# A change to a kernel

A Trainium2 kernel in Tile for eight cores. Each change is traced through the code before it is run; then its result is given, and at the end why.

## The inputs

From the reference program:

~~~python
kernel_name = 'mk_flamingo_gated_d1_seqx_r4_0554d2'
~~~

The reference program's inputs, by name, type and shape, before any split over the cores:

~~~text
x: bfloat16 [8, 256, 256]
ctx_768: bfloat16 [8, 120, 192]
g_xattn: bfloat16 [1]
g_ffn: bfloat16 [1]
L0_xattn_Wq: bfloat16 [256, 512]
L0_xattn_Wk: bfloat16 [192, 512]
L0_xattn_Wv: bfloat16 [192, 512]
L0_xattn_Wout: bfloat16 [512, 256]
L0_xattn_bout: bfloat16 [256]
L0_ffn_gate_w: bfloat16 [256, 8]
L0_ffn_w_gate: bfloat16 [8, 256, 512]
L0_ffn_w_up: bfloat16 [8, 256, 512]
L0_ffn_w_down: bfloat16 [8, 512, 256]
L0_ffn_ws_gate: bfloat16 [256, 512]
L0_ffn_ws_up: bfloat16 [256, 512]
L0_ffn_ws_down: bfloat16 [512, 256]
~~~

## The kernel

This version passes the check below.

~~~python
import concourse.bass as bass
from concourse import mybir
from concourse.libnrt import PhysicalAddress, get_dma_mask_from_physical, logical_to_physical_core_id
from concourse.masks import make_identity
F32 = mybir.dt.float32
BF16 = mybir.dt.bfloat16
ACT = mybir.ActivationFunctionType
ALU = mybir.AluOpType
AX = mybir.AxisListType
HEADS = 8
NCTX = 120
LN_EPS = 1e-5
TOPK_EPS = 1e-20
CAP = 128
def input_shard_spec():
    cores = ("core_a", "core_b", "hbm")
    return {"x": (cores, None, None), "ctx_768": (cores, None, None)}
def kernel(tc, ins, outs):
    nc = tc.nc
    out = outs[0]
    x = ins["x"]
    ctx = ins["ctx_768"]
    from contextlib import ExitStack
    with ExitStack() as es:
        cp = es.enter_context(tc.sbuf_pool(name="const", bufs=1))
        wp = es.enter_context(tc.sbuf_pool(name="work", bufs=1))
        hp = es.enter_context(tc.sbuf_pool(name="hid", bufs=3))
        pp = es.enter_context(tc.psum_pool(name="ps", bufs=6))
        yp = es.enter_context(tc.psum_pool(name="yps", bufs=1))
        def bank(dt=F32):
            n = 512 if dt == F32 else 1024
            return pp.tile([128, n], dt, name="bank", tag="bank")
        xs = cp.tile([128, 2, 256], BF16, name="xs")
        nc.sync.dma_start(out=xs[:], in_=x[0].rearrange("(p t) h -> p t h", t=2))
        cs = cp.tile([NCTX, 192], BF16, name="cs")
        nc.scalar.dma_start(out=cs[:], in_=ctx[0])
        wk = cp.tile([96, 2, 512], BF16, name="wk")
        nc.sync.dma_start(out=wk[:], in_=ins["L0_xattn_Wk"].rearrange("(p c) n -> p c n", c=2))
        wq = cp.tile([128, 2, 512], BF16, name="wq")
        nc.scalar.dma_start(out=wq[:], in_=ins["L0_xattn_Wq"].rearrange("(p c) n -> p c n", c=2))
        nc.scalar.preload_act_table_set("natural_log_exp_and_others")
        gx = cp.tile([128, 2], BF16, name="gx")
        nc.sync.dma_start(out=gx[:, 0:1], in_=ins["g_xattn"][:].partition_broadcast(128))
        nc.sync.dma_start(out=gx[:, 1:2], in_=ins["g_ffn"][:].partition_broadcast(128))
        wv = cp.tile([96, 2, 512], BF16, name="wv")
        nc.sync.dma_start(out=wv[:], in_=ins["L0_xattn_Wv"].rearrange("(p c) n -> p c n", c=2))
        bo = cp.tile([1, 256], BF16, name="bo")
        nc.sync.dma_start(out=bo[:], in_=ins["L0_xattn_bout"][:].unsqueeze(0))
        wo = cp.tile([128, 4, 256], BF16, name="wo")
        nc.sync.dma_start(out=wo[:], in_=ins["L0_xattn_Wout"].rearrange("(k p) n -> p k n", p=128))
        gw = cp.tile([128, 2, 8], BF16, name="gw")
        nc.sync.dma_start(out=gw[:], in_=ins["L0_ffn_gate_w"].rearrange("(p c) e -> p c e", c=2))
        WG, WU, WD = [], [], []
        srcs = [("L0_ffn_ws_gate", "L0_ffn_ws_up", "L0_ffn_ws_down", None)] + [
            ("L0_ffn_w_gate", "L0_ffn_w_up", "L0_ffn_w_down", e) for e in range(8)
        ]
        for i, (g, u, d, e) in enumerate(srcs):
            sel = (lambda n: ins[n] if e is None else ins[n][e])
            tg = cp.tile([128, 2, 512], BF16, name=f"wg{i}")
            nc.sync.dma_start(out=tg[:], in_=sel(g).rearrange("(p c) n -> p c n", c=2))
            tu = cp.tile([128, 2, 512], BF16, name=f"wu{i}")
            nc.sync.dma_start(out=tu[:], in_=sel(u).rearrange("(p c) n -> p c n", c=2))
            td = cp.tile([128, 4, 256], BF16, name=f"wd{i}")
            nc.sync.dma_start(out=td[:], in_=sel(d).rearrange("(p c) n -> p c n", c=4))
            WG.append(tg), WU.append(tu), WD.append(td)
        order = es.enter_context(ExitStack())
        order.enter_context(
            tc.manual_schedule(
                engines={mybir.EngineType.PE, mybir.EngineType.Activation, mybir.EngineType.DVE, mybir.EngineType.Pool}
            )
        )
        ident = cp.tile([128, 128], BF16, name="ident")
        make_identity(nc, ident[:])
        ones = cp.tile([128, 128], BF16, name="ones")
        nc.vector.memset(ones[:], 1.0)
        eps = cp.tile([128, 1], F32, name="eps")
        nc.vector.memset(eps[:], LN_EPS)
        kbd = cp.tile([128, 4, 2, NCTX], BF16, name="kbd")
        nc.vector.memset(kbd[:], 0.0)
        vx = cp.tile([NCTX, 8, 65], BF16, name="vx")
        nc.vector.memset(vx[:, :, 64:65], 1.0)
        upper = cp.tile([128, 128], BF16, name="upper")
        nc.gpsimd.memset(upper[:], 1.0)
        nc.gpsimd.affine_select(
            out=upper[:], in_=upper[:], compare_op=ALU.is_gt, fill=0.0, base=0, pattern=[[1, 128]], channel_multiplier=-1
        )
        ioti = cp.tile([128, 256], mybir.dt.int32, name="ioti")
        nc.gpsimd.iota(ioti[:], pattern=[[1, 256]], base=1, channel_multiplier=0)
        iot = cp.tile([128, 256], BF16, name="iot")
        nc.gpsimd.tensor_copy(iot[:], ioti[:])
        euler = cp.tile([128, 16], F32, name="euler")
        nc.gpsimd.memset(euler[:], 2.718281828459045)
        every = cp.tile([128, 7, 2, 256], BF16, name="every")
        nc.gpsimd.memset(every[:], 0.0)
        po = [yp.tile([128, 512], F32, name=f"po{t}", tag=f"yb{t}") for t in range(2)]
        def warm(n):
            for _ in range(n):
                nc.tensor.matmul(po[1][:, 256:384], ones[:], ones[:], start=True, stop=True, skip_group_check=True)
        warm(24)
        pc = bank(BF16)
        pcv = pc[:96, 0:240].rearrange("p (c n) -> p c n", c=2)
        for c in range(2):
            nc.tensor.transpose(pcv[:, c, :], cs[:, c::2], ident[:NCTX, :NCTX])
        st1 = wp.tile([128, 2, 6], F32, name="st1")
        mv1 = wp.tile([128, 2, 2], F32, name="mv1")
        rs1 = wp.tile([128, 2], F32, name="rs1")
        for t in range(2):
            nc.vector.bn_stats(out=st1[:, t, :], in_=xs[:, t, :])
        for t in range(2):
            nc.vector.bn_aggr(out=mv1[:, t, :], in_=st1[:, t, :])
        cT = cp.tile([96, 2, NCTX], BF16, name="cT")
        nc.vector.tensor_copy(cT[:], pcv)
        nc.scalar.activation(rs1[:], mv1[:, :, 1], ACT.Ln, bias=eps[:])
        nc.scalar.activation(rs1[:], rs1[:], ACT.Exp, scale=-0.5)
        xn = wp.tile([128, 2, 256], BF16, name="xn")
        for t in range(2):
            nc.vector.tensor_scalar(
                xn[:, t, :], xs[:, t, :], mv1[:, t, 0:1], rs1[:, t : t + 1], ALU.subtract, ALU.mult
            )
        warm(5)
        pks = [bank(), bank()]
        for m in range(4):
            pkv = pks[m // 2][:, 0:240].rearrange("p (m n) -> p m n", m=2)
            for c in range(2):
                nc.tensor.matmul(pkv[:, m % 2, :], wk[:, c, m * 128 : (m + 1) * 128], cT[:, c, :], start=(c == 0), stop=(c == 1))
        def kcopy(m2, eng):
            pkv = pks[m2][:, 0:240].rearrange("p (m n) -> p m n", m=2)
            eng(kbd[0:64, 2 * m2 : 2 * m2 + 2, 0, :], pkv[0:64])
            eng(kbd[64:128, 2 * m2 : 2 * m2 + 2, 1, :], pkv[64:128])
        kcopy(0, nc.scalar.copy)
        warm(2)
        xT = wp.tile([128, 2, 256], BF16, name="xT")
        pxs = [bank(BF16), bank(BF16)]
        for t in range(2):
            for c in range(2):
                nc.tensor.transpose(pxs[c][:, t * 128 : (t + 1) * 128], xn[:, t, c::2], ident[:])
        nc.vector.tensor_copy(xT[:, 0, :], pxs[0][:, 0:256])
        nc.scalar.copy(xT[:, 1, :], pxs[1][:, 0:256])
        kcopy(1, nc.vector.tensor_copy)
        qT = wp.tile([128, 4, 256], BF16, name="qT")
        pqs = [bank(), bank()]
        for k in range(4):
            for c in range(2):
                nc.tensor.matmul(
                    pqs[k // 2][:, (k % 2) * 256 : (k % 2 + 1) * 256], wq[:, c, k * 128 : (k + 1) * 128], xT[:, c, :],
                    start=(c == 0), stop=(c == 1),
                )
        for g in range(2):
            nc.scalar.mul(qT[:, 2 * g : 2 * g + 2, :], pqs[g][:].rearrange("p (m n) -> p m n", m=2), 0.125)
        tgc = wp.tile([128, 2], F32, name="tgc")
        tg2 = cp.tile([128, 2], F32, name="tg2")
        tgb = wp.tile([1, 256], BF16, name="tgb")
        nc.vector.tensor_scalar(tgc[:], gx[:], 30.0, -30.0, ALU.min, ALU.max)
        nc.scalar.activation(tgc[:], tgc[:], ACT.Exp, scale=2.0)
        nc.vector.tensor_scalar(tgc[:], tgc[:], 1.0, None, ALU.add)
        nc.vector.reciprocal(tgc[:], tgc[:])
        nc.vector.tensor_scalar(tg2[:], tgc[:], -2.0, 1.0, ALU.mult, ALU.add)
        negm = wp.tile([128, 2, 8], BF16, name="negm")
        eT = wp.tile([NCTX, 2, 8, 128], BF16, name="eT")
        att = wp.tile([128, 2, 512], BF16, name="att")
        rsum = wp.tile([128, 2, 8], F32, name="rsum")
        aT = wp.tile([128, 2, 4, 128], BF16, name="aT")
        pst, pav, pat = {}, {}, {}
        def maxes(t, g):
            psim = bank()
            for pr in range(2):
                k = g * 2 + pr
                nc.tensor.matmul(
                    psim[:, pr * 240 : (pr + 1) * 240], qT[:, k, t * 128 : (t + 1) * 128],
                    kbd[:, k].rearrange("p a n -> p (a n)"), start=True, stop=True,
                )
            nc.vector.tensor_reduce(
                out=negm[:, t, g * 4 : g * 4 + 4], in_=psim[:, 0:480].rearrange("p (h n) -> p h n", h=4),
                axis=AX.X, op=ALU.max, negate=True,
            )
        def sims(t, g):
            pst[t, g] = bank()
            for j in range(4):
                k, a = g * 2 + j // 2, j % 2
                nc.tensor.matmul(
                    pst[t, g][:NCTX, j * 128 : (j + 1) * 128], kbd[:, k, a, :], qT[:, k, t * 128 : (t + 1) * 128],
                    start=(j == 0), stop=False, skip_group_check=True,
                )
        def exps(t, g):
            for j in range(4):
                h = g * 4 + j
                nc.tensor.matmul(
                    pst[t, g][:NCTX, j * 128 : (j + 1) * 128], negm[:, t, h : h + 1].to_broadcast([128, NCTX]), ident[:],
                    start=False, stop=(j == 3), skip_group_check=True,
                )
            nc.scalar.activation(
                eT[:, t, g * 4 : g * 4 + 4, :], pst[t, g][:NCTX, :].rearrange("p (h n) -> p h n", h=4), ACT.Exp
            )
        def av(t, g):
            pav[t, g] = bank()
            for j in range(4):
                h = g * 4 + j
                nc.tensor.matmul(pav[t, g][:, j * 65 : (j + 1) * 65], eT[:, t, h, :], vx[:, h, :], start=True, stop=True)
        def norm(t, g):
            v = pav[t, g][:, 0:260].rearrange("p (h d) -> p h d", h=4)
            r = rsum[:, t, g * 4 : g * 4 + 4]
            nc.vector.reciprocal(r, v[:, :, 64])
            nc.vector.tensor_tensor(
                att[:, t, g * 256 : (g + 1) * 256].rearrange("p (h d) -> p h d", h=4),
                v[:, :, 0:64], r.unsqueeze(2).to_broadcast([128, 4, 64]), ALU.mult,
            )
        def att_t(t, g):
            pat[t, g] = bank(BF16)
            for k in range(2):
                kk = 2 * g + k
                nc.tensor.transpose(pat[t, g][:, k * 128 : (k + 1) * 128], att[:, t, kk * 128 : (kk + 1) * 128], ident[:])
        def att_copy(t, g, eng):
            eng(aT[:, t, 2 * g : 2 * g + 2, :], pat[t, g][:, 0:256].rearrange("p (k n) -> p k n", k=2))
        def wout(t, g):
            for k in range(2 * g, 2 * g + 2):
                nc.tensor.matmul(
                    po[t][:, 0:256], aT[:, t, k, :], wo[:, k, :], start=False, stop=(k == 3), skip_group_check=True
                )
        maxes(0, 0)
        maxes(0, 1)
        pv = bank()
        for c in range(2):
            nc.tensor.matmul(pv[:NCTX, :], cT[:, c, :], wv[:, c, :], start=(c == 0), stop=(c == 1))
        sims(0, 0)
        nc.scalar.activation(
            vx[:, :, 0:64], pv[:NCTX, :].rearrange("p (h d) -> p h d", h=8), ACT.Copy, scale=tg2[:NCTX, 0:1]
        )
        sims(0, 1)
        maxes(1, 0)
        exps(0, 0)
        maxes(1, 1)
        exps(0, 1)
        sims(1, 0)
        sims(1, 1)
        pgs = bank()
        for c in range(2):
            nc.tensor.matmul(pgs[:, 0:8], ones[:], gw[:, c, :], start=(c == 0), stop=(c == 1))
        for t in range(2):
            nc.tensor.matmul(po[t][:, 0:256], ident[:], xs[:, t, :], start=True, stop=False, skip_group_check=True)
        av(0, 0)
        exps(1, 0)
        av(0, 1)
        exps(1, 1)
        norm(0, 0)
        norm(0, 1)
        att_t(0, 0)
        att_copy(0, 0, nc.scalar.copy)
        av(1, 0)
        att_t(0, 1)
        att_copy(0, 1, nc.scalar.copy)
        av(1, 1)
        norm(1, 0)
        norm(1, 1)
        nc.vector.tensor_scalar(tgb[:], bo[:], tg2[0:1, 0:1], None, ALU.mult)
        wout(0, 0)
        att_t(1, 0)
        att_copy(1, 0, nc.scalar.copy)
        wout(0, 1)
        nc.tensor.matmul(po[0][:, 0:256], ones[0:1, :], tgb[:], start=False, stop=True, skip_group_check=True)
        att_t(1, 1)
        att_copy(1, 1, nc.scalar.copy)
        nc.tensor.matmul(po[1][:, 0:256], ones[0:1, :], tgb[:], start=False, stop=False, skip_group_check=True)
        wout(1, 0)
        wout(1, 1)
        h1 = wp.tile([128, 2, 256], BF16, name="h1")
        l1 = wp.tile([128, 2, 256], BF16, name="l1")
        x2 = wp.tile([128, 2, 256], BF16, name="x2")
        st2 = wp.tile([128, 2, 6], F32, name="st2")
        mv2 = wp.tile([128, 2, 2], F32, name="mv2")
        rs2 = wp.tile([128, 2], F32, name="rs2")
        hrs = wp.tile([128, 2], F32, name="hrs")
        nmr = wp.tile([128, 1], F32, name="nmr")
        gws = wp.tile([128, 2, 8], F32, name="gws")
        gwc = wp.tile([128, 2, 2, 8], BF16, name="gwc")
        def stats2(t):
            nc.vector.bn_stats(out=st2[:, t, :], in_=po[t][:, 0:256])
            nc.vector.bn_aggr(out=mv2[:, t, :], in_=st2[:, t, :])
        def rstd2(t):
            nc.scalar.activation(rs2[:, t : t + 1], mv2[:, t, 1:2], ACT.Ln, bias=eps[:])
            nc.scalar.activation(rs2[:, t : t + 1], rs2[:, t : t + 1], ACT.Exp, scale=-0.5)
        def high(t):
            nc.scalar.copy(h1[:, t, :], po[t][:, 0:256])
        def low(t):
            nc.vector.tensor_tensor(l1[:, t, :], po[t][:, 0:256], h1[:, t, :], ALU.subtract)
        def transposed(src, t, dst, eng):
            ps = bank(BF16)
            for c in range(2):
                nc.tensor.transpose(ps[:, c * 128 : (c + 1) * 128], src[:, t, c::2], ident[:])
            eng(dst[:, :, t * 128 : (t + 1) * 128], ps[:, 0:256].rearrange("p (c n) -> p c n", c=2))
        h1T = wp.tile([128, 2, 256], BF16, name="h1T")
        l1T = wp.tile([128, 2, 256], BF16, name="l1T")
        x2T = wp.tile([128, 2, 256], BF16, name="x2T")
        for c in range(2):
            nc.vector.scalar_tensor_tensor(gws[:, c, :], pgs[:, 0:8], -1.0 / 256.0, gw[:, c, :], ALU.mult, ALU.add)
        nc.vector.tensor_copy(gwc[:, 0], gws[:])
        stats2(0)
        high(0)
        rstd2(0)
        nc.vector.tensor_tensor(gwc[:, 1], gws[:], gwc[:, 0], ALU.subtract)
        low(0)
        nc.vector.tensor_scalar(x2[:, 0, :], po[0][:, 0:256], mv2[:, 0, 0:1], rs2[:, 0:1], ALU.subtract, ALU.mult)
        stats2(1)
        high(1)
        rstd2(1)
        transposed(x2, 0, x2T, nc.scalar.copy)
        transposed(h1, 0, h1T, nc.scalar.copy)
        low(1)
        nc.vector.tensor_scalar(x2[:, 1, :], po[1][:, 0:256], mv2[:, 1, 0:1], rs2[:, 1:2], ALU.subtract, ALU.mult)
        nc.gpsimd.tensor_scalar(hrs[:], rs2[:], 0.5, None, ALU.mult)
        y = bank()[:].rearrange("p (t n) -> p t n", t=2)
        nc.tensor.matmul(y[:, 0, :], ident[:], h1[:, 0, :], start=True, stop=False, skip_group_check=True)
        nc.tensor.matmul(y[:, 0, :], ident[:], l1[:, 0, :], start=False, stop=False, skip_group_check=True)
        transposed(h1, 1, h1T, nc.scalar.copy)
        transposed(l1, 0, l1T, nc.vector.tensor_copy)
        transposed(l1, 1, l1T, nc.vector.tensor_copy)
        for src in (h1, l1):
            nc.tensor.matmul(y[:, 1, :], ident[:], src[:, 1, :], start=False, stop=False, skip_group_check=True)
        transposed(x2, 1, x2T, nc.vector.tensor_copy)
        junk = wp.tile([128, 1], F32, name="junk")
        nc.scalar.activation(junk[:], h1T[:, 0, 255:256], ACT.Silu)
        pr_ = bank()
        prv = pr_[:, 0:16].rearrange("p (t e) -> p t e", t=2)
        ppos = bank()
        gbank, ubank = [bank(), bank()], [bank(), bank()]
        sp = yp.tile([128, 512], F32, name="sp", tag="yb0")
        yop = yp.tile([128, 512], F32, name="yop", tag="yb1")
        sgs, hids = {}, {}
        def activate(key, b):
            sgs[key] = hp.tile([128, 512], BF16, name="sg", tag="sg")
            nc.scalar.activation(sgs[key][:], gbank[b][:], ACT.Silu)
        def product(key, b):
            hids[key] = hp.tile([128, 512], BF16, name="hd", tag="hd")
            nc.vector.tensor_tensor(hids[key][:], ubank[b][:], sgs[key][:], ALU.mult)
        def shared_product(key, b, half):
            if half == 0:
                hids[key] = hp.tile([128, 512], BF16, name="hd", tag="hd")
            o = slice(half * 256, (half + 1) * 256)
            nc.vector.scalar_tensor_tensor(
                hids[key][:, o], ubank[b][:, o], tg2[:, 1:2], sgs[key][:, o], ALU.mult, ALU.mult
            )
        def shared_mm(half, ps, w):
            for j in range(2):
                for c in range(2):
                    nc.tensor.matmul(
                        ps[:, j * 256 : (j + 1) * 256], w[:, c, half * 2 + j :: 4], x2T[:, c, :], start=(c == 0), stop=(c == 1)
                    )
        for t in range(2):
            terms = [(h1T, 0), (h1T, 1), (l1T, 0)]
            for i, (src, part) in enumerate(terms):
                for c in range(2):
                    nc.tensor.matmul(
                        prv[:, t, :], src[:, c, t * 128 : (t + 1) * 128], gwc[:, part, c, :],
                        start=(i == 0 and c == 0), stop=(i == 2 and c == 1),
                    )
        shared_mm(0, gbank[0], WG[0])
        activate("s0", 0)
        shared_mm(0, ubank[0], WU[0])
        mx = wp.tile([128, 2, 8], F32, name="mx")
        mr = wp.tile([128, 2, 8], F32, name="mr")
        for t in range(2):
            nc.vector.max(out=mx[:, t, :], in_=prv[:, t, :])
        nc.vector.memset(mx[:, :, 2:8], 3.0e38)
        for t in range(2):
            nc.vector.match_replace(out=mr[:, t, :], in_to_replace=mx[:, t, :], in_values=prv[:, t, :], imm_value=-3.0e38)
        mask = wp.tile([128, 2, 8], BF16, name="mask")
        nc.vector.tensor_tensor(mask[:], mr[:], prv, ALU.not_equal)
        dl = wp.tile([128, 2, 8], F32, name="dl")
        nc.vector.tensor_tensor(dl[:], prv, mx[:, :, 0:1].to_broadcast([128, 2, 8]), ALU.subtract)
        pposv = ppos[:, 0:16].rearrange("p (t e) -> p t e", t=2)
        nc.tensor.matmul(pposv[:, 0, :], upper[:], mask[:, 0, :], start=True, stop=True)
        nc.tensor.matmul(pposv[:, 1, :], ones[:], mask[:, 0, :], start=True, stop=False)
        nc.tensor.matmul(pposv[:, 1, :], upper[:], mask[:, 1, :], start=False, stop=True)
        for t in range(2):
            nc.tensor.matmul(ppos[0:1, 32:40], ones[:, 0:1], mask[:, t, :], start=(t == 0), stop=(t == 1))
        slot = wp.tile([128, 2, 8], F32, name="slot")
        nc.vector.scalar_tensor_tensor(slot[:], pposv, 1.0, mask[:], ALU.add, ALU.mult)
        cnt = wp.tile([1, 8], mybir.dt.int32, name="cnt")
        nc.vector.tensor_scalar(cnt[:], ppos[0:1, 32:40], float(CAP), 1.0, ALU.min, ALU.max)
        tot = wp.tile([1, 9], mybir.dt.int32, name="tot")
        G = cp.tile([128, 8, 2, CAP], BF16, name="G")
        def onehot(e):
            for t in range(2):
                nc.vector.tensor_scalar(G[:, e, t, :], iot[:, 0:CAP], slot[:, t, e : e + 1], None, ALU.is_equal)
        onehot(0)
        shared_mm(1, gbank[1], WG[0])
        activate("s1", 1)
        shared_mm(1, ubank[1], WU[0])
        for half in range(2):
            shared_product("s0", 0, half)
        onehot(1)
        for half in range(2):
            shared_product("s1", 1, half)
        nc.vector.tensor_copy(tot[:, 0:8], ppos[0:1, 32:40])
        nc.vector.tensor_reduce(out=tot[:, 8:9], in_=ppos[0:1, 32:40], axis=AX.X, op=ALU.max)
        th = wp.tile([128, 2, 8], F32, name="th")
        for t in range(2):
            nc.scalar.activation(th[:, t, :], dl[:, t, :], ACT.Tanh, scale=hrs[:, t : t + 1])
        pd = wp.tile([128, 2, 8], F32, name="pd")
        pe_ = wp.tile([128, 2, 8], F32, name="pe")
        nc.gpsimd.tensor_scalar(pd[:], th[:], -1.0, 1.0, ALU.mult, ALU.add)
        nc.vector.reciprocal(pd[:], pd[:])
        nc.vector.scalar_tensor_tensor(pe_[:], th[:], 1.0, pd[:], ALU.add, ALU.mult)
        pm = wp.tile([128, 2, 8], F32, name="pm")
        nc.gpsimd.tensor_tensor(pm[:], pe_[:], mask[:], ALU.mult)
        onehot(2)
        ss = wp.tile([128, 2, 2], F32, name="ss")
        nc.vector.tensor_reduce(out=ss[:, 0, :], in_=pe_[:], axis=AX.X, op=ALU.add)
        nc.vector.tensor_reduce(out=ss[:, 1, :], in_=pm[:], axis=AX.X, op=ALU.add)
        den = wp.tile([128, 2], F32, name="den")
        nc.vector.scalar_tensor_tensor(den[:], ss[:, 0, :], TOPK_EPS, ss[:, 1, :], ALU.mult, ALU.add)
        rd = wp.tile([128, 2], F32, name="rd")
        nc.vector.reciprocal(rd[:], den[:])
        wt = wp.tile([128, 2, 8], F32, name="wt")
        nc.vector.scalar_tensor_tensor(
            wt[:], pm[:], tg2[:, 1:2], rd[:].unsqueeze(2).to_broadcast([128, 2, 8]), ALU.mult, ALU.mult
        )
        D = cp.tile([128, 8, 2, 128], BF16, name="D")
        for e in range(8):
            for t in range(2):
                nc.gpsimd.tensor_scalar(D[:, e, t, :], ident[:], wt[:, t, e : e + 1], None, ALU.mult)
        xgp = bank()
        xgs, ssb, yos = {}, {}, {}
        def shared_down(half):
            hd = hids[f"s{half}"]
            for j in range(2):
                m = half * 2 + j
                for t in range(2):
                    nc.tensor.matmul(
                        y[:, t, :], hd[:, j * 256 + t * 128 : j * 256 + (t + 1) * 128], WD[0][:, m, :],
                        start=False, stop=False, skip_group_check=True,
                    )
        def load_widths():
            _, ns = nc.values_load_multi_w_load_instructions(
                cnt[0:1, 0:8], engines=[mybir.EngineType.PE], min_val=1, max_val=CAP,
                skip_runtime_bounds_check_because="cnt is clamped to 1 .. CAP when it is written",
            )
            regs = [nc.tensor.shape_register(e) for e in range(8)]
            for e in range(0, 8, 4):
                nc.tensor.move_shape(regs[e : e + 4], [[(1, n)] for n in ns[e : e + 4]])
            return regs
        def gather(e, dynamic=True):
            for c in range(2):
                for t in range(2):
                    o, r = xgp[:, c * CAP : (c + 1) * CAP], G[:, e, t, :]
                    if dynamic:
                        o, r = o.shape_from_register(widths[e]), r.shape_from_register(widths[e])
                    nc.tensor.matmul(o, x2[:, t, c::2], r, start=(t == 0), stop=(t == 1), skip_group_check=True)
            xgs[e] = hp.tile([128, 2, CAP], BF16, name="xg", tag="xg")
            nc.scalar.copy(xgs[e][:], xgp[:, 0 : 2 * CAP].rearrange("p (c n) -> p c n", c=2))
        def gate_up(e):
            b = e % 2
            for ps, w in ((gbank[b], WG[e + 1]), (ubank[b], WU[e + 1])):
                for m in range(4):
                    for c in range(2):
                        nc.tensor.matmul(
                            ps[:, m * CAP : (m + 1) * CAP].shape_from_register(widths[e]), w[:, c, m::4],
                            xgs[e][:, c, :].shape_from_register(widths[e]),
                            start=(c == 0), stop=(c == 1), skip_group_check=True,
                        )
            activate(e, b)
        def scatter_weights(e):
            for t in range(2):
                nc.tensor.matmul(sp[:CAP, t * 128 : (t + 1) * 128], G[:, e, t, :], D[:, e, t, :], start=True, stop=True)
            ssb[e] = hp.tile([128, 2, 128], BF16, name="ssb", tag="ssb")
            nc.vector.tensor_copy(ssb[e][:CAP], sp[:CAP, 0:256].rearrange("p (t n) -> p t n", t=2))
        def down(e):
            for m in range(4):
                nc.tensor.matmul(
                    yop[:CAP, 0:256], hids[e][:, m * CAP : (m + 1) * CAP], WD[e + 1][:, m, :], start=(m == 0), stop=(m == 3)
                )
            yos[e] = hp.tile([128, 256], BF16, name="yo", tag="yo")
            nc.scalar.copy(yos[e][:CAP], yop[:CAP, 0:256])
        def scatter(e, last=False):
            for t in range(2):
                nc.tensor.matmul(
                    y[:, t, :], ssb[e][:CAP, t, :], yos[e][:CAP, :], start=False, stop=last, skip_group_check=True
                )
        nc.tensor.matmul(xgp[:, 0 : 2 * CAP], ident[:], x2T[:, 0, 0 : 2 * CAP], start=True, stop=True, skip_group_check=True)
        gather(0, dynamic=False)
        widths = load_widths()
        shared_down(0)
        for i in range(8):
            gate_up(i)
            if i + 1 < 8:
                gather(i + 1)
            if i == 0:
                shared_down(1)
            if i + 3 < 8:
                onehot(i + 3)
            if i >= 2:
                scatter_weights(i - 2)
            if i >= 1:
                down(i - 1)
            if i >= 3:
                scatter(i - 3)
            product(i, i % 2)
        scatter_weights(6)
        scatter(5)
        scatter_weights(7)
        down(7)
        scatter(6)
        scatter(7, last=True)
        trio = [mybir.EngineType.PE, mybir.EngineType.Activation, mybir.EngineType.DVE]
        bounded = "counts of 256 tokens"
        most = nc.values_load(tot[0:1, 8:9], engines=trio, min_val=0, max_val=256, skip_runtime_bounds_check_because=bounded)
        order.close()
        def rest(e):
            g2 = hp.tile([128, 2, 128], BF16, name="g2", tag="g2")
            for t in range(2):
                nc.vector.tensor_scalar(g2[:, t, :], iot[:, CAP : CAP + 128], slot[:, t, e : e + 1], None, ALU.is_equal)
            for c in range(2):
                for t in range(2):
                    nc.tensor.matmul(xgp[:, c * 128 : (c + 1) * 128], x2[:, t, c::2], g2[:, t, :], start=(t == 0), stop=(t == 1))
            xg = hp.tile([128, 2, 128], BF16, name="xg2", tag="xg2")
            nc.scalar.copy(xg[:], xgp[:, 0:256].rearrange("p (c n) -> p c n", c=2))
            for ps, w in ((gbank[0], WG[e + 1]), (ubank[0], WU[e + 1])):
                for m in range(4):
                    for c in range(2):
                        nc.tensor.matmul(
                            ps[:, m * 128 : (m + 1) * 128], w[:, c, m::4], xg[:, c, :], start=(c == 0), stop=(c == 1)
                        )
            sg = hp.tile([128, 512], BF16, name="sg", tag="sg")
            nc.scalar.activation(sg[:], gbank[0][:], ACT.Silu)
            hd = hp.tile([128, 512], BF16, name="hd", tag="hd")
            nc.vector.tensor_tensor(hd[:], ubank[0][:], sg[:], ALU.mult)
            for t in range(2):
                nc.tensor.matmul(sp[:, t * 128 : (t + 1) * 128], g2[:, t, :], D[:, e, t, :], start=True, stop=True)
            sb = hp.tile([128, 2, 128], BF16, name="ssb", tag="ssb")
            nc.vector.tensor_copy(sb[:], sp[:, 0:256].rearrange("p (t n) -> p t n", t=2))
            for m in range(4):
                nc.tensor.matmul(
                    yop[:, 0:256], hd[:, m * 128 : (m + 1) * 128], WD[e + 1][:, m, :], start=(m == 0), stop=(m == 3)
                )
            yo = hp.tile([128, 256], BF16, name="yo", tag="yo")
            nc.scalar.copy(yo[:], yop[:, 0:256])
            for t in range(2):
                nc.tensor.matmul(y[:, t, :], sb[:, t, :], yo[:], start=False, stop=True, skip_group_check=True)
        with tc.If(most > CAP, preferred_fallthrough_block=False):
            for e in range(8):
                n = nc.values_load(
                    tot[0:1, e : e + 1], engines=trio, min_val=0, max_val=256, skip_runtime_bounds_check_because=bounded
                )
                with tc.If(n > CAP):
                    rest(e)
        ob = wp.tile([128, 2, 256], BF16, name="ob")
        with tc.collective(replica_groups=[list(range(8))], shared_outs=[every[:]], sems=2) as cc:
            for t in range(2):
                (nc.vector.tensor_copy if t else nc.scalar.copy)(ob[:, t, :], y[:, t, :])
            for arm in tc.SwitchCoreId([mybir.EngineType.Pool], n=128):
                rank = arm.logical % 8
                base = arm.logical - rank
                root = logical_to_physical_core_id(base, arm.node_id_4)
                if rank:
                    dst = PhysicalAddress.from_phys(root, node_id=arm.node_id_4)
                    for t in range(2):
                        cc.remote_dma(
                            every[:, rank - 1, t, :], ob[:, t, :], remote_sem=cc.sems[t],
                            pid=dst.pnc, routing_id=dst.rid,
                            dma_engine_mask=get_dma_mask_from_physical(arm.pa.phys, root),
                        )
                else:
                    inc = 0
                    for r in range(1, 8):
                        src = logical_to_physical_core_id(base + r, arm.node_id_4)
                        inc += bin(get_dma_mask_from_physical(src, root)).count("1")
                    cc.wait_entry_barrier(synchronizes=[every[:]])
                    for t in range(2):
                        cc.wait_inc(cc.sems[t], inc, acquire=[every[:, :, t, :]])
        ov = out.rearrange("r (p t) h -> p r t h", t=2)
        for t in range(2):
            nc.sync.dma_start(out=ov[:, 0, t, :], in_=ob[:, t, :])
            nc.scalar.dma_start(out=ov[:, 1:8, t, :], in_=every[:, :, t, :])
~~~

## The check

Each version is built for the chip and then run in the instruction-level simulator with its race detector on. The run must end, and the outputs must be finite and agree with the reference within bounds. A version can fail by a data race, a semaphore race, a deadlock, NaN or inf, wrong values, a read of memory that it has not written, or a refusal by the build. The simulator fills memory that was never written with NaN and refuses most reads of bytes that still belong to an earlier tile. Tile gives a tile its slot at its first write; tiles of one tag take their slots in the order in which the code first writes them, while other ready work may be reordered; a deadlock over slots is found when the kernel is built. The race detector takes semaphore waits and drains, with what follows from them, as order. Queue order serves between TensorE's matmuls and transposes, except in the row-tile case below; on another engine it does not order a compute instruction's write after an earlier compute instruction's read, whatever the distance. It also counts as data races, when nothing orders them, two engines on one PSUM bank and 32-partition quadrant, reads included; two matmuls from different row tiles of one tiling mode into one bank and quadrant; and two Pool instructions in which different Q7 cores both read or both write the same 16 partitions, the cores being counted from each operand's start partition. A wait on an engine's compute instruction covers its earlier compute instructions. Most reads of SBUF or PSUM bytes last written under another tensor's name are refused, padding included.

## Change 1, to the kernel above

~~~diff
--- before.py
+++ after.py
@@ -137,6 +137,9 @@
         nc.vector.tensor_copy(xT[:, 0, :], pxs[0][:, 0:256])
         nc.scalar.copy(xT[:, 1, :], pxs[1][:, 0:256])
         kcopy(1, nc.vector.tensor_copy)
+        tgc = wp.tile([128, 2], F32, name="tgc")
+        nc.vector.tensor_scalar(tgc[:], gx[:], 30.0, -30.0, ALU.min, ALU.max)
+        nc.scalar.activation(tgc[:], tgc[:], ACT.Exp, scale=2.0)
         qT = wp.tile([128, 4, 256], BF16, name="qT")
         pqs = [bank(), bank()]
         for k in range(4):
@@ -145,16 +148,13 @@
                     pqs[k // 2][:, (k % 2) * 256 : (k % 2 + 1) * 256], wq[:, c, k * 128 : (k + 1) * 128], xT[:, c, :],
                     start=(c == 0), stop=(c == 1),
                 )
-        for g in range(2):
-            nc.scalar.mul(qT[:, 2 * g : 2 * g + 2, :], pqs[g][:].rearrange("p (m n) -> p m n", m=2), 0.125)
-        tgc = wp.tile([128, 2], F32, name="tgc")
         tg2 = cp.tile([128, 2], F32, name="tg2")
         tgb = wp.tile([1, 256], BF16, name="tgb")
-        nc.vector.tensor_scalar(tgc[:], gx[:], 30.0, -30.0, ALU.min, ALU.max)
-        nc.scalar.activation(tgc[:], tgc[:], ACT.Exp, scale=2.0)
         nc.vector.tensor_scalar(tgc[:], tgc[:], 1.0, None, ALU.add)
         nc.vector.reciprocal(tgc[:], tgc[:])
         nc.vector.tensor_scalar(tg2[:], tgc[:], -2.0, 1.0, ALU.mult, ALU.add)
+        for g in range(2):
+            nc.scalar.mul(qT[:, 2 * g : 2 * g + 2, :], pqs[g][:].rearrange("p (m n) -> p m n", m=2), 0.125)
         negm = wp.tile([128, 2, 8], BF16, name="negm")
         eT = wp.tile([NCTX, 2, 8, 128], BF16, name="eT")
         att = wp.tile([128, 2, 512], BF16, name="att")
@@ -241,6 +241,13 @@
         exps(1, 0)
         av(0, 1)
         exps(1, 1)
+        gws = wp.tile([128, 2, 8], F32, name="gws")
+        gwc = wp.tile([128, 2, 2, 8], BF16, name="gwc")
+        nc.vector.tensor_scalar(tgb[:], bo[:], tg2[0:1, 0:1], None, ALU.mult)
+        for c in range(2):
+            nc.vector.scalar_tensor_tensor(gws[:, c, :], pgs[:, 0:8], -1.0 / 256.0, gw[:, c, :], ALU.mult, ALU.add)
+        nc.vector.tensor_copy(gwc[:, 0], gws[:])
+        nc.vector.tensor_tensor(gwc[:, 1], gws[:], gwc[:, 0], ALU.subtract)
         norm(0, 0)
         norm(0, 1)
         att_t(0, 0)
@@ -251,7 +258,6 @@
         av(1, 1)
         norm(1, 0)
         norm(1, 1)
-        nc.vector.tensor_scalar(tgb[:], bo[:], tg2[0:1, 0:1], None, ALU.mult)
         wout(0, 0)
         att_t(1, 0)
         att_copy(1, 0, nc.scalar.copy)
@@ -270,8 +276,6 @@
         rs2 = wp.tile([128, 2], F32, name="rs2")
         hrs = wp.tile([128, 2], F32, name="hrs")
         nmr = wp.tile([128, 1], F32, name="nmr")
-        gws = wp.tile([128, 2, 8], F32, name="gws")
-        gwc = wp.tile([128, 2, 2, 8], BF16, name="gwc")
         def stats2(t):
             nc.vector.bn_stats(out=st2[:, t, :], in_=po[t][:, 0:256])
             nc.vector.bn_aggr(out=mv2[:, t, :], in_=st2[:, t, :])
@@ -290,18 +294,14 @@
         h1T = wp.tile([128, 2, 256], BF16, name="h1T")
         l1T = wp.tile([128, 2, 256], BF16, name="l1T")
         x2T = wp.tile([128, 2, 256], BF16, name="x2T")
-        for c in range(2):
-            nc.vector.scalar_tensor_tensor(gws[:, c, :], pgs[:, 0:8], -1.0 / 256.0, gw[:, c, :], ALU.mult, ALU.add)
-        nc.vector.tensor_copy(gwc[:, 0], gws[:])
         stats2(0)
         high(0)
         rstd2(0)
-        nc.vector.tensor_tensor(gwc[:, 1], gws[:], gwc[:, 0], ALU.subtract)
-        low(0)
+        stats2(1)
         nc.vector.tensor_scalar(x2[:, 0, :], po[0][:, 0:256], mv2[:, 0, 0:1], rs2[:, 0:1], ALU.subtract, ALU.mult)
-        stats2(1)
         high(1)
         rstd2(1)
+        low(0)
         transposed(x2, 0, x2T, nc.scalar.copy)
         transposed(h1, 0, h1T, nc.scalar.copy)
         low(1)
@@ -475,6 +475,9 @@
                 nc.tensor.matmul(
                     y[:, t, :], ssb[e][:CAP, t, :], yos[e][:CAP, :], start=False, stop=last, skip_group_check=True
                 )
+        trio = [mybir.EngineType.PE, mybir.EngineType.Activation, mybir.EngineType.DVE]
+        bounded = "counts of 256 tokens"
+        most = nc.values_load(tot[0:1, 8:9], engines=trio, min_val=0, max_val=256, skip_runtime_bounds_check_because=bounded)
         nc.tensor.matmul(xgp[:, 0 : 2 * CAP], ident[:], x2T[:, 0, 0 : 2 * CAP], start=True, stop=True, skip_group_check=True)
         gather(0, dynamic=False)
         widths = load_widths()
@@ -493,17 +496,12 @@
                 down(i - 1)
             if i >= 3:
                 scatter(i - 3)
+            if i == 7:
+                scatter_weights(6)
+                scatter_weights(7)
             product(i, i % 2)
-        scatter_weights(6)
         scatter(5)
-        scatter_weights(7)
-        down(7)
         scatter(6)
-        scatter(7, last=True)
-        trio = [mybir.EngineType.PE, mybir.EngineType.Activation, mybir.EngineType.DVE]
-        bounded = "counts of 256 tokens"
-        most = nc.values_load(tot[0:1, 8:9], engines=trio, min_val=0, max_val=256, skip_runtime_bounds_check_because=bounded)
-        order.close()
         def rest(e):
             g2 = hp.tile([128, 2, 128], BF16, name="g2", tag="g2")
             for t in range(2):
@@ -542,6 +540,9 @@
                 )
                 with tc.If(n > CAP):
                     rest(e)
+        down(7)
+        scatter(7, last=True)
+        order.close()
         ob = wp.tile([128, 2, 256], BF16, name="ob")
         with tc.collective(replica_groups=[list(range(8))], shared_outs=[every[:]], sems=2) as cc:
             for t in range(2):
~~~

### Trace

1. Hunks in order.
 - H1/H2: `tgc` allocation, its clamp and its Exp move before the q matmuls. The add, reciprocal and `tg2` move before the two `nc.scalar.mul` into `qT`.
 - H3/H4/H5: `gws`/`gwc` allocations, the three `gws`/`gwc[:,0]` ops, `gwc[:,1]` and `tgb` move before `norm(0, 0)`; they touch `pgs`, `gw`, `bo`, `tg2`.
 - H6: `stats2(1)` comes before the x2[0] op, and `low(0)` after `rstd2(1)`; banks po[0], po[1].
 - H7: `most` is loaded before `gather(0)`.
 - H8: `scatter_weights(6)`/`(7)` move into trip i=7, before `product`; tag ssb, bank sp.
 - H9: `down(7)`, `scatter(7, last=True)` and `order.close()` move after the If.

2. H1/H2. `gx` is filled by two DMAs, then clamp (DVE), Exp (ACT), add, reciprocal, `tg2` (DVE). Does the ACT queue wait on something behind itself? Exp needs only the clamp, which follows `kcopy(1, ...)` on DVE; that needs `pks[1]`, written before the transposes. The ACT muls then need `pqs`, which need `xT`, whose ACT half is already issued. No cycle. `tg2` is first read by the `vx` activation, later in the text.

3. H3. Who writes before the read? `pgs` is written by PE in `pgs[:, 0:8]` before the po seeds and `av(0, 0)`; `gw` and `bo` by DMA, `tg2` in step 2. DVE now meets `gws` before `norm(0, 0)`. Could PE be stuck before `pgs` for want of a bank that `norm` would free? The av banks that `norm` frees are first written after `pgs`, so PE's path to `pgs` depends only on `maxes`, the `vx` activation and `exps`, none behind `gws`. `pgs` is released sooner than before, easing the six slots. The scalar_tensor_tensor ops have one PSUM input each, within the one-PSUM-input limit the Trainium skill gives for VectorE. `gwc[:,1]` still follows `gwc[:,0]`.

4. H6. DVE order becomes st(0), st(1), x2[0], low(0), low(1), x2[1]; ACT is high(0), rstd(0), high(1), rstd(1). `low(0)` reads `h1[:,0]` from `high(0)`; `x2[0]` reads rs2 from `rstd2(0)`; `stats2(1)` needs po[1], complete after `wout(1, 1)`. PE's first transpose needs x2[0], which waits on none of PE's later work. ACT and DVE on the same po bank are tracked by Tile. Closed.

5. H7. `tot[:, 8:9]` is written by the `tensor_reduce` after the shared products, earlier on DVE. PE's load waits for that; DVE needs `shared_mm(1, ubank[1], ...)`, already ahead on PE. No cycle. `most` stays live beside the width registers; no printed line shows a register limit.

6. H8, tag ssb, bufs=3. Trip 0 allocates none; trip 4 allocates ssb[2] and reads ssb[1]. Trip 7: `scatter_weights(5)`, `down(6)`, `scatter(4)` frees ssb[4], then 6 and 7 allocate: live 5, 6, 7, exactly three. `scatter(4)` precedes on PE and needs yos[4], made in trip 5. G[6], G[7] came from `onehot` in trips 3 and 4. sp is rewritten only after each copy; Tile supplies that wait.

7. H9. Does `rest` starve? At the If, `scatter(5)` and `scatter(6)` have freed ssb[5], ssb[6]; still held are ssb[7] and hids[7]. `rest` takes one hd and one ssb per expert, up to eight. A strict ring of three would reach the held slot at the third expert, behind `down(7)`. Slots come from a free pool, so the two others alternate, each freed by its own expert's last read. yo holds nothing live; sgs[7] was consumed by `product(7, 1)`. No cycle.

8. Does `rest` clobber data of expert 7? It writes xgp, gbank[0], ubank[0], sp, yop. Expert 7 used gbank[1] and ubank[1], already multiplied into hids[7]; ssb[7] is already in SBUF. `down(7)` restarts yop with `start=(m == 0)`. In y every later matmul has `start=False`, so the sum only changes order; the Trainium skill says the last-matmul flag has no observable effect, so the stop in `rest` does not end the accumulation.

9. The If now lies inside `manual_schedule`. In written order `rest` runs g2, matmuls, copies forward only, so a fixed order gives no cycle. Whether the builder accepts an If there is not shown.

10. `ob` reads y after `scatter(7, last=True)`, still in Tile's tracking. The riskiest access is `down(7)` reading hids[7] across the If; the free-pool allocation with two spare hd slots closes it. The forecast is a pass, with the remaining doubt on the If inside the manual order and the slots held across it.

Verdict before the run: it passes the check (chance of passing: 76 in 100).

### Result

The version deadlocked.

~~~text
concourse.bass_interp.DeadlockException: Deadlock detected!
Tile hd_981 (needed by I-947, BassTileConditionalBlock from kernel.py::536) is waiting for a slot of tag 'hd' (without tag= or offset=, a tile's tag is its name) of pool 'hid' (bufs=3); only 1 of that tag's slots is held (by hd_941), but this control-flow block can't start until as many are free as its body uses.
If the tiles on a line above must be live at the same time, raise bufs= for their tag or give some of them another tag.
Core 0, ins I-1324, InstMatmult from kernel.py::468 deadlocked waiting for instruction I-1321, InstTensorCopy from kernel.py::533 to complete in instruction I-1324
Core 0, ins I-1324, InstMatmult from kernel.py::468 deadlocked waiting for instruction I-1274, InstTensorCopy from kernel.py::533 to complete in instruction I-1324
Core 0, ins I-1324, InstMatmult from kernel.py::468 deadlocked waiting for instruction I-947, BassTileConditionalBlock from kernel.py::536 to start in instruction I-1324
Core 0, ins I-1325, InstMatmult from kernel.py::468 deadlocked waitin
~~~

## Trying a fix

The message names the block from line 536, `with tc.If(most > CAP, ...)`: it wants `hd_981` and cannot start until as many `hd` slots are free as its body uses. One of three is held, by `hd_941`, which the code makes out as `hids[7]` from `product(7, 1)`. Its last read is `down(7)`, which the change put behind the block. The matmul I-1324, line 468 in `down`, in turn waits for the block and for copies at line 533 in `rest`, so neither starts. The two free slots do not suffice: the block claims its slots before it starts, not expert by expert. `ssb[7]`, last read by `scatter(7, last=True)`, holds one `ssb` slot likewise; the printed message has no line on it. Expert 7's two tiles need slots outside the body's tags; `wp` supplies them and keeps the new order.

~~~diff
--- before.py
+++ after.py
@@ -330,5 +330,8 @@
             nc.scalar.activation(sgs[key][:], gbank[b][:], ACT.Silu)
         def product(key, b):
-            hids[key] = hp.tile([128, 512], BF16, name="hd", tag="hd")
+            if key == 7:
+                hids[key] = wp.tile([128, 512], BF16, name="hd7")
+            else:
+                hids[key] = hp.tile([128, 512], BF16, name="hd", tag="hd")
             nc.vector.tensor_tensor(hids[key][:], ubank[b][:], sgs[key][:], ALU.mult)
         def shared_product(key, b, half):
@@ -462,5 +465,8 @@
             for t in range(2):
                 nc.tensor.matmul(sp[:CAP, t * 128 : (t + 1) * 128], G[:, e, t, :], D[:, e, t, :], start=True, stop=True)
-            ssb[e] = hp.tile([128, 2, 128], BF16, name="ssb", tag="ssb")
+            if e == 7:
+                ssb[e] = wp.tile([128, 2, 128], BF16, name="ssb7")
+            else:
+                ssb[e] = hp.tile([128, 2, 128], BF16, name="ssb", tag="ssb")
             nc.vector.tensor_copy(ssb[e][:CAP], sp[:CAP, 0:256].rearrange("p (t n) -> p t n", t=2))
         def down(e):
~~~

At the block, `down(6)`, `scatter(5)` and `scatter(6)` have released the other `hd` and `ssb` tiles, and `yo` and `sg` hold nothing live, so all three slots of each tag the body uses become free. The two `wp` tiles add 1024 and 512 bytes per partition, small beside the space left. Remaining doubt: `most` kept in registers beside the widths, and the block inside the manual order, which the deadlock may have hidden. A pass is likely. Chance of passing: 83 in 100.

The patched version passed the check.

The run confirms that the block starts once expert 7's two tiles lie outside `hd` and `ssb`, and that `most` beside the widths and the If inside the manual order are accepted; the patched version was not run on a chip. The patch cures the fault for the check, keeps every move of the change and gives up only 1536 bytes per partition. That `ssb[7]` alone would have blocked is not proven, since both tiles were moved together.

## Why change 1 failed

The rule that decides is the message's own: a control-flow block starts only when as many slots of a tag are free as its body uses. It fits the way a Tile If is scheduled, as one discrete unit. The other half of the cycle is data as well as order: `down(7)` rewrites `yop`, which `rest` copies out first.

The earlier kernel was protected because `down(7)` and `scatter(7, last=True)` preceded the If, leaving no `hd` or `ssb` tile live across it.

On a chip. The build stops while the instructions are being ordered, so no program exists and nothing reaches a chip.

The trace in hindsight. Step 7 went wrong. It found the right place, "still held are ssb[7] and hids[7]", then closed it with "Slots come from a free pool, so the two others alternate". That assumed the block could start with two free slots and make do with them. The step had counted up to eight `hd` tiles in the block and one held tile whose reader comes after it; what it left out is that the slots the whole body uses must be free before the block starts, so its "No cycle" was false.

Step 9 repeated the error: "`rest` runs g2, matmuls, copies forward only, so a fixed order gives no cycle" looked inside the block but not at what must be free before it. Its open question, whether an If is accepted there, was settled by the patched version, which passed. Step 10 named `hids[7]` across the If as the riskiest access, then closed it with the same two spare slots. Step 8 noted that `down(7)` restarts `yop` but did not draw from it that `down(7)` must wait for the copies of `yop` in `rest`. Step 6's count of three live `ssb` tiles stands.

To carry over. When a tile's last reader moves past a Tile If whose body allocates from the same tag, count the slots held at the block's entry and require the whole body's need to be free then, especially where a manual order, or a buffer that the block also uses, keeps that reader behind the block.
